# Macaron FFN: sum-of-squares gram passes for the first feed-forward block, the bookkeeping of the halved operand, and the order of the Vector engine's per-step work

A Trainium2 kernel in raw Bass, reviewed for correctness before it was run.

## The reference

~~~python
import numpy as np
import jax
import jax.numpy as jnp
def _softmax(x, axis=-1):
    return jax.nn.softmax(x, axis=axis)
def _gelu(x):
    return jax.nn.gelu(x, approximate=True)
def _silu(x):
    return jax.nn.silu(x)
def _sigmoid(x):
    return jax.nn.sigmoid(x)
def _layernorm(x, axis=-1, eps=1e-05):
    m = jnp.mean(x, axis=axis, keepdims=True)
    v = jnp.var(x, axis=axis, keepdims=True)
    return (x - m) / jnp.sqrt(v + eps)
def _scatter_add(tgt, idx, src, axis=0):
    return tgt.at[idx].add(src)
def _segment_sum(src, seg, n):
    return jax.ops.segment_sum(src, seg, n)
kernel_name = 'mk_macaron_d1_jaxref_r8_368061'
def setup_inputs(seed: int=0):
    np.random.seed(seed)
    _w = jnp.asarray
    def _L0_attn_setup():
        import jax, jax.numpy as jnp
        import numpy as np
        B, T, D = (8, 512, 128)
        def log_g(x):
            return jnp.where(x >= 0, jnp.log(jnp.maximum(x, 0) + 0.5), -jax.nn.softplus(-x))
        key = jax.random.key(seed)
        kx, kf, ki, kh = jax.random.split(key, 4)
        s = 1.0 / np.sqrt(D).astype(np.float32)
        return {'x': jax.random.normal(kx, (B, T, D), dtype=jnp.float32), 'Wf': jax.random.normal(kf, (D, D), dtype=jnp.float32) * s, 'Wi': jax.random.normal(ki, (D, D), dtype=jnp.float32) * s, 'Wh': jax.random.normal(kh, (D, D), dtype=jnp.float32) * s}
    _L0_attn_in = _L0_attn_setup()
    def _L0_ffn_setup():
        import jax, jax.numpy as jnp
        import numpy as np
        EPS = 1e-08
        def _ternary_linear(x, w):
            alpha = jnp.mean(jnp.abs(w))
            w_t = jnp.sign(w) * (jnp.abs(w) > 0.5 * alpha).astype(w.dtype)
            w_q = w + jax.lax.stop_gradient(w_t - w)
            d = x.shape[-1]
            rms = jnp.sqrt(jnp.sum(x * x, axis=-1, keepdims=True)) / jnp.sqrt(jnp.asarray(d, x.dtype))
            x_norm = x / (rms + EPS)
            return jnp.einsum('bsd,fd->bsf', x_norm, w_q)
        key = jax.random.key(seed)
        k1, k2, k3 = jax.random.split(key, 3)
        d_model, d_ff = (128, 512)
        B, S = (4, 512)
        x = jax.random.normal(k1, (B, S, d_model), dtype=jnp.float32)
        w_up = jax.random.normal(k2, (d_ff, d_model), dtype=jnp.float32) * 0.02
        w_down = jax.random.normal(k3, (d_model, d_ff), dtype=jnp.float32) * 0.02
        return {'x': x, 'w_up': w_up, 'w_down': w_down}
    _L0_ffn_in = _L0_ffn_setup()
    _d = {'L0_attn_x': _L0_attn_in['x'], 'L0_attn_Wf': _L0_attn_in['Wf'], 'L0_attn_Wi': _L0_attn_in['Wi'], 'L0_attn_Wh': _L0_attn_in['Wh'], 'L0_ffn_w_up': _L0_ffn_in['w_up'], 'L0_ffn_w_down': _L0_ffn_in['w_down']}
    _x0 = _d['L0_attn_x']
    _d['L0_attn_x'] = jax.random.normal(jax.random.fold_in(jax.random.key(seed), 1), (32, 256, 128), dtype=_x0.dtype)
    del _x0
    return _d
def reference(L0_attn_x, L0_attn_Wf, L0_attn_Wi, L0_attn_Wh, L0_ffn_w_up, L0_ffn_w_down):
    def _L0_attn_ref(x, Wf, Wi, Wh):
        import jax, jax.numpy as jnp
        import numpy as np
        B, T, D = (8, 512, 128)
        def log_g(x):
            return jnp.where(x >= 0, jnp.log(jnp.maximum(x, 0) + 0.5), -jax.nn.softplus(-x))
        log_f = jax.nn.log_sigmoid(jnp.einsum('btd,ed->bte', x, Wf))
        log_i = jax.nn.log_sigmoid(jnp.einsum('btd,ed->bte', x, Wi))
        log_tilde_h = log_g(jnp.einsum('btd,ed->bte', x, Wh))
        b, t, d = x.shape
        log_h0 = jnp.full((b, 1, d), jnp.log(jnp.float32(0.5)), dtype=x.dtype)
        log_values = jnp.concatenate([log_h0, log_i + log_tilde_h], axis=1)
        a_star = jnp.concatenate([jnp.zeros((b, 1, d), x.dtype), jnp.cumsum(log_f, axis=1)], axis=1)
        log_h0_plus_b_star = jax.lax.associative_scan(jnp.logaddexp, log_values - a_star, axis=1)
        log_h = a_star + log_h0_plus_b_star
        return jnp.exp(log_h)[:, 1:]
    def _L0_ffn_ref(x, w_up, w_down):
        import jax, jax.numpy as jnp
        import numpy as np
        EPS = 1e-08
        def _ternary_linear(x, w):
            alpha = jnp.mean(jnp.abs(w))
            w_t = jnp.sign(w) * (jnp.abs(w) > 0.5 * alpha).astype(w.dtype)
            w_q = w + jax.lax.stop_gradient(w_t - w)
            d = x.shape[-1]
            rms = jnp.sqrt(jnp.sum(x * x, axis=-1, keepdims=True)) / jnp.sqrt(jnp.asarray(d, x.dtype))
            x_norm = x / (rms + EPS)
            return jnp.einsum('bsd,fd->bsf', x_norm, w_q)
        h = jax.nn.gelu(_ternary_linear(x, w_up), approximate=False)
        return _ternary_linear(h, w_down)
    x = L0_attn_x
    x = x + 0.5 * _L0_ffn_ref(_layernorm(x, axis=-1), L0_ffn_w_up, L0_ffn_w_down)
    x = x + _L0_attn_ref(_layernorm(x, axis=-1), L0_attn_Wf, L0_attn_Wi, L0_attn_Wh)
    x = x + 0.5 * _L0_ffn_ref(_layernorm(x, axis=-1), L0_ffn_w_up, L0_ffn_w_down)
    return x
_drawn_inputs = setup_inputs
def setup_inputs(seed=0):
    import zlib
    import numpy as np
    out = dict(_drawn_inputs(seed))
    spreads = {}
    factors = {}
    for name, (base, spread) in spreads.items():
        noise = np.random.default_rng([zlib.crc32(name.encode()), seed]).standard_normal(out[name].shape)
        drawn = base * np.exp(spread * noise) if base else spread * noise
        out[name] = jnp.asarray(drawn.astype(out[name].dtype))
    for name, factor in factors.items():
        out[name] = (out[name] * factor).astype(out[name].dtype)
    return out
~~~

## The kernel before

This version passed the check below.

~~~python
from contextlib import ExitStack
import concourse.bass as bass
from concourse import mybir
F32 = mybir.dt.float32
F16 = mybir.dt.float16
BF16 = mybir.dt.bfloat16
ALU = mybir.AluOpType
ACT = mybir.ActivationFunctionType
AXIS = mybir.AxisListType
P = 128
TILES = 4
GT = TILES * P
LN_EPS = 1e-5
RMS_EPS = 1e-8
H_SPLIT = 256.0
XN_SPLIT = 4096.0
POOL_TILES = 2
HALF = P // 2
OFF_DIAGONAL = -float(2 ** 60)
def build_macaron(nc, x_in, w_f, w_i, w_h, w_up, w_down, x_out):
    batch, seq, d = x_in.shape
    dff = w_up.shape[0]
    chunks = dff // P
    tiles = batch * seq // P
    groups = tiles // TILES
    assert d == P and chunks == 4 and GT % seq == 0 and groups % 2 == 0
    x_src = x_in.rearrange("b s d -> (b s) d").rearrange("(n p) d -> p n d", p=P)
    x_dst = x_out.rearrange("b s d -> (b s) d").rearrange("(n p) d -> p n d", p=P)
    with ExitStack() as ctx:
        def sb(name, shape, dt=F32):
            return ctx.enter_context(nc.sbuf_tensor(name, shape, dt))
        def sem(name):
            return ctx.enter_context(nc.semaphore(name))
        X = sb("X", [P, tiles, d])
        ident = sb("ident", [P, P])
        ident16 = sb("ident16", [P, P], BF16)
        off_diag = sb("off_diag", [P, TILES, HALF], BF16)
        ones = sb("ones", [P, P])
        half = sb("half", [P, 4 * TILES])
        minus_half = sb("minus_half", [P, TILES])
        up_raw = sb("up_raw", [P, chunks, d])
        down_raw = sb("down_raw", [P, dff])
        gate_raw = sb("gate_raw", [P, 3, d])
        below = sb("below", [P, dff])
        up_t = sb("up_t", [P, dff])
        down_t = sb("down_t", [P, dff])
        abs_sum = sb("abs_sum", [P, 2])
        limit = sb("limit", [P, 4])
        up_w = sb("up_w", [P, dff], F16)
        down_w = sb("down_w", [P, chunks, d], F16)
        gate_w = sb("gate_w", [P, 3, d])
        st = sb("st", [P, 3, 2, TILES, 6])
        mv = [sb(f"mv{l}", [P, tiles, 3]) for l in range(3)]
        neg_mean = [sb(f"neg_mean{l}", [P, tiles]) for l in range(3)]
        shift = sb("shift", [P, tiles])
        rstd = [sb(f"rstd{l}", [P, tiles]) for l in range(3)]
        var_eps = sb("var_eps", [P, 2, TILES])
        root = [sb(f"root{l}", [P, 2, 2 * TILES, 2]) for l in range(3)]
        den = [sb(f"den{l}", [P, 2, 2 * TILES]) for l in range(3)]
        xn = sb("xn", [P, 2, TILES, d])
        xt_hi = sb("xt_hi", [P, 2, GT], F16)
        xt_lo = sb("xt_lo", [P, 2, GT], F16)
        h_hi = sb("h_hi", [P, 2, chunks, GT], F16)
        h_lo = sb("h_lo", [P, 2, chunks, GT], F16)
        h_half = sb("h_half", [P, 2, chunks, GT], F16)
        square_junk = sb("square_junk", [P, 2, TILES, P], BF16)
        ssq = sb("ssq", [P, 2, TILES])
        rms = sb("rms", [P, 2, TILES])
        rms_den = sb("rms_den", [P, 2, TILES])
        y_scale = sb("y_scale", [P, 2, TILES])
        xt = sb("xt", [P, 2, GT])
        sig_h = sb("sig_h", [P, 2, GT])
        sig_i = sb("sig_i", [P, 2, GT])
        cand = sb("cand", [P, 2, GT])
        inject = sb("inject", [P, 2, GT])
        hidden = sb("hidden", [P, 2, GT])
        T = ctx.enter_context(nc.psum_tensor("T", [P, GT], F32))
        G = ctx.enter_context(nc.psum_tensor("G", [P, TILES, P], F32))
        U01 = ctx.enter_context(nc.psum_tensor("U01", [P, 2, GT], F32))
        U23 = ctx.enter_context(nc.psum_tensor("U23", [P, 2, GT], F32))
        Y = ctx.enter_context(nc.psum_tensor("Y", [P, 2, TILES, d], F32))
        U = [U01, U23]
        Z = [[U01[:, 0, :], U01[:, 1, :], U23[:, 0, :]],
             [U23[:, 1, :], Y[:, 0].rearrange("p t d -> p (t d)"), Y[:, 1].rearrange("p t d -> p (t d)")]]
        O = G
        x_loaded = [sem(f"x_loaded{g}") for g in range(groups)]
        x_stored = sem("x_stored")
        w_up_loaded, w_down_loaded, w_gate_loaded = sem("w_up_loaded"), sem("w_down_loaded"), sem("w_gate_loaded")
        consts_set, ident_zero = sem("consts_set"), sem("ident_zero")
        wsum_done, wtotal_done, limit_done = sem("wsum_done"), sem("wtotal_done"), sem("limit_done")
        mask_done = sem("mask_done")
        below_done, ternary_done = sem("below_done"), sem("ternary_done")
        w_turned, w_taken = sem("w_turned"), sem("w_taken")
        stats_done = [sem(f"stats_done{l}") for l in range(3)]
        mv_done = [sem(f"mv_done{l}") for l in range(3)]
        var_set = [sem(f"var_set{l}") for l in range(3)]
        root_done = [sem(f"root_done{l}") for l in range(3)]
        den_done = [sem(f"den_done{l}") for l in range(3)]
        rstd_done = [sem(f"rstd_done{l}") for l in range(3)]
        shift_done, xn_act_ready = sem("shift_done"), sem("xn_act_ready")
        xn_ready, xt_ready, xt_taken, hi_ready = sem("xn_ready"), sem("xt_ready"), sem("xt_taken"), sem("hi_ready")
        up_ready, gelu_done = sem("up_ready"), sem("gelu_done")
        h_hi_done, h_lo_done, h_half_done = sem("h_hi_done"), sem("h_lo_done"), sem("h_half_done")
        gram_done, ssq_done, rms_ready = sem("gram_done"), sem("ssq_done"), sem("rms_ready")
        rms_den_done, y_scale_done = sem("rms_den_done"), sem("y_scale_done")
        down_done, ffn_added = sem("down_done"), sem("ffn_added")
        gate_ready, sig_done, cand_done = sem("gate_ready"), sem("sig_done"), sem("cand_done")
        inject_done, scan_done = sem("inject_done"), sem("scan_done")
        turned_back, rnn_added = sem("turned_back"), sem("rnn_added")
        block = ctx.enter_context(nc.Block())
        def cols(g, n=TILES):
            return slice(g * TILES, g * TILES + n)
        def links(l):
            singles = 4 if l == 0 else groups
            return [(l, g, 1) for g in range(singles)] + [(l, g, 2) for g in range(singles, groups, 2)]
        def link_of(l, g):
            return next(i for i, (_, first, n) in enumerate(links(l)) if first <= g < first + n)
        def by_both(n):
            return groups + 2 <= n < 2 * groups
        def of_ffn(F):
            return F % groups
        @block.sync
        def _(sp):
            for g in range(groups):
                if g == 2:
                    sp.wait_ge(w_up_loaded, 16)
                    sp.wait_ge(w_down_loaded, 16)
                sp.dma_start(X[:, cols(g), :], x_src[:, cols(g), :]).then_inc(x_loaded[g], 16)
            for g in range(groups):
                sp.wait_ge(ffn_added, groups + g + 1)
                sp.dma_start(x_dst[:, cols(g), :], X[:, cols(g), :]).then_inc(x_stored, 16)
            sp.wait_ge(x_stored, 16 * groups)
        @block.gpsimd
        def _(pool):
            eng = nc.gpsimd
            eng.memset(ident[:], 0.0).then_inc(ident_zero, 1)
            eng.memset(ones[:], 1.0).then_inc(consts_set, 1)
            eng.memset(half[:], 0.5).then_inc(consts_set, 1)
            eng.memset(minus_half[:], -0.5).then_inc(consts_set, 1)
            pool.wait_ge(ident_zero, 1)
            eng.affine_select(out=ident[:], in_=ident[:], compare_op=ALU.not_equal, fill=1.0, base=0,
                              pattern=[[-1, P]], channel_multiplier=1).then_inc(consts_set, 1)
            def gram_constants():
                eng.memset(ident16[:], 0.0).then_inc(ident_zero, 1)
                eng.memset(off_diag[:], OFF_DIAGONAL).then_inc(ident_zero, 1)
                pool.wait_ge(ident_zero, 3)
                eng.affine_select(out=ident16[:], in_=ident16[:], compare_op=ALU.not_equal, fill=1.0, base=0,
                                  pattern=[[-1, P]], channel_multiplier=1).then_inc(consts_set, 1)
                for n in range(2):
                    eng.affine_select(out=off_diag[:], in_=off_diag[:], compare_op=ALU.not_equal, fill=0.0, base=-n * HALF,
                                      pattern=[[0, TILES], [-1, HALF]], channel_multiplier=1).then_inc(mask_done, 1)
                    pool.wait_ge(mask_done, n + 1)
            def ln_roots(i, l, first, n):
                w, par = n * TILES, i % 2
                pool.wait_ge(mv_done[l], i + 1)
                eng.tensor_scalar(mv[l][:, cols(first, w), 2], mv[l][:, cols(first, w), 1], RMS_EPS ** 2, LN_EPS * RMS_EPS ** 2,
                                  ALU.mult, ALU.add).then_inc(var_set[l], 1)
                eng.tensor_scalar(neg_mean[l][:, cols(first, w)], mv[l][:, cols(first, w), 0], -1.0, 1.0,
                                  ALU.mult, ALU.mult).then_inc(var_set[l], 1)
                pool.wait_ge(var_set[l], 2 * (i + 1))
                eng.tensor_tensor(root[l][:, par, 0:w, :], mv[l][:, cols(first, w), 1:3], half[:, 0:2 * w].rearrange("p (t e) -> p t e", e=2),
                                  ALU.pow).then_inc(root_done[l], 1)
                pool.wait_ge(root_done[l], i + 1)
                eng.tensor_tensor(den[l][:, par, 0:w], root[l][:, par, 0:w, 0], root[l][:, par, 0:w, 1],
                                  ALU.add).then_inc(den_done[l], 1)
            def rnn_scales(g):
                pool.wait_ge(var_set[1], 2 * (g + 1))
                eng.tensor_tensor(rstd[1][:, cols(g)], var_eps[:, g % 2, :], minus_half[:],
                                  ALU.pow).then_inc(rstd_done[1], 1)
                pool.wait_ge(rstd_done[1], g + 1)
                eng.tensor_tensor(shift[:, cols(g)], neg_mean[1][:, cols(g)], rstd[1][:, cols(g)],
                                  ALU.mult).then_inc(shift_done, 1)
            def norm(n):
                l, g = divmod(n, groups)
                pool.wait_ge(rstd_done[l], link_of(l, g) + 1)
                if n >= 2:
                    pool.wait_ge(xt_ready, n - 1)
                for t in range(POOL_TILES if by_both(n) else TILES):
                    c = g * TILES + t
                    m = eng.tensor_scalar(xn[:, n % 2, t, :], X[:, c, :], neg_mean[l][:, c:c + 1], rstd[l][:, c:c + 1],
                                          ALU.add, ALU.mult)
                m.then_inc(xn_ready, 1)
            def rms_step(F):
                par = F % 2
                pool.wait_ge(ssq_done, F + 1)
                eng.tensor_tensor(rms[:, par, :], ssq[:, par, :], half[:, 0:TILES], ALU.pow).then_inc(rms_ready, 1)
                pool.wait_ge(rms_ready, F + 1)
                eng.tensor_scalar(rms_den[:, par, :], rms[:, par, :], 2.0 * ((1.0 if F < groups else 2.0) / dff) ** 0.5, 2.0 * H_SPLIT * RMS_EPS,
                                  ALU.mult, ALU.add).then_inc(rms_den_done, 1)
            def inject_step(g):
                pool.wait_ge(cand_done, g + 1)
                pool.wait_ge(sig_done, 3 * g + 2)
                if g >= 2:
                    pool.wait_ge(scan_done, g - 1)
                eng.tensor_tensor(inject[:, g % 2, :], sig_i[:, g % 2, :], cand[:, g % 2, :], ALU.mult).then_inc(inject_done, 1)
            gram_constants()
            ln_roots(0, *links(0)[0])
            norm(0)
            ln_roots(1, *links(0)[1])
            norm(1)
            ln_roots(2, *links(0)[2])
            for s in range(0, 3 * groups):
                k, r, q = s, s - groups, s - 2 * groups
                if 0 <= k - 2 < groups:
                    rms_step(k - 2)
                if 0 <= q - 2 < groups:
                    rms_step(q - 2 + groups)
                if s + 2 < 3 * groups:
                    norm(s + 2)
                if 0 <= r < groups:
                    inject_step(r)
                if 0 <= s - 13 < groups:
                    rnn_scales(s - 13)
                if k == 0:
                    ln_roots(3, *links(0)[3])
                if k + 4 < groups and k % 2 == 1:
                    ln_roots(link_of(0, k + 3), *links(0)[link_of(0, k + 3)])
                if 0 <= s - 28 < groups:
                    ln_roots(link_of(2, s - 28), *links(2)[link_of(2, s - 28)])
            rms_step(2 * groups - 2)
            rms_step(2 * groups - 1)
        @block.scalar
        def _(act):
            eng = nc.scalar
            eng.dma_start(up_raw[:], w_up.rearrange("(c p) d -> p c d", p=P)).then_inc(w_up_loaded, 16)
            eng.dma_start(down_raw[:], w_down).then_inc(w_down_loaded, 16)
            for n, w in enumerate((w_h, w_i, w_f)):
                eng.dma_start(gate_raw[:, n, :], w).then_inc(w_gate_loaded, 16)
            act.preload_act_table(ACT.Gelu)
            def high_part(F):
                n = F if F < groups else F + groups
                act.wait_ge(xt_ready, n + 1)
                if F >= 2:
                    act.wait_ge(up_ready, 2 * F - 2)
                eng.mul(xt_hi[:, F % 2, :], T[:], XN_SPLIT).then_inc(hi_ready, 1)
            def rnn_moments(g):
                act.wait_ge(mv_done[1], g + 1)
                if g >= 2:
                    act.wait_ge(rstd_done[1], g - 1)
                eng.activation(var_eps[:, g % 2, :], mv[1][:, cols(g), 1], ACT.Copy, bias=LN_EPS).then_inc(var_set[1], 1)
                eng.mul(neg_mean[1][:, cols(g)], mv[1][:, cols(g), 0], -1.0).then_inc(var_set[1], 1)
            def norm_tile(n, t):
                g = n - groups
                act.wait_ge(shift_done, g + 1)
                act.wait_ge(xt_ready, n - 1)
                c = g * TILES + t
                eng.activation(xn[:, n % 2, t, :], X[:, c, :], ACT.Identity, bias=shift[:, c:c + 1],
                               scale=rstd[1][:, c:c + 1]).then_inc(xn_act_ready, 1)
            def gelu(F, part):
                act.wait_ge(up_ready, 2 * F + part + 1)
                eng.activation(U[part][:], U[part][:], ACT.Gelu, scale=1.0 / XN_SPLIT).then_inc(gelu_done, 1)
            def h_high(F, part):
                act.wait_ge(gelu_done, 2 * F + part + 1)
                if F >= 2:
                    act.wait_ge(down_done, F - 1)
                eng.mul(h_hi[:, F % 2, 2 * part:2 * part + 2, :], U[part][:], H_SPLIT).then_inc(h_hi_done, 1)
            def copy_turned(g):
                act.wait_ge(xt_ready, groups + g + 1)
                if g >= 2:
                    act.wait_ge(gate_ready, 3 * (g - 1))
                eng.copy(xt[:, g % 2, :], T[:]).then_inc(xt_taken, 1)
            def gate(g, n):
                act.wait_ge(gate_ready, 3 * g + n + 1)
                if n == 1 and g >= 2:
                    act.wait_ge(inject_done, g - 1)
                out = (sig_h[:, g % 2, :], sig_i[:, g % 2, :], Z[g % 2][2])[n]
                eng.activation(out, Z[g % 2][n], ACT.Sigmoid).then_inc(sig_done, 1)
            def turned(n):
                if groups <= n < 2 * groups:
                    copy_turned(n - groups)
                elif n < 3 * groups:
                    high_part(n if n < groups else n - groups)
            def sum_squares(F):
                act.wait_ge(gram_done, F + 1)
                if F >= 2:
                    act.wait_ge(rms_ready, F - 1)
                for t in range(TILES):
                    m = eng.activation(square_junk[:, F % 2, t, 0:HALF], G[:, t, 0:HALF], ACT.Relu, accum_out=ssq[:, F % 2, t:t + 1])
                m.then_inc(ssq_done, 1)
            def ffn(F, n_next):
                gelu(F, 0)
                turned(n_next)
                h_high(F, 0)
                gelu(F, 1)
                h_high(F, 1)
                if F not in (0, groups):
                    sum_squares(F - 1)
            act.wait_ge(w_turned, 1)
            eng.copy(up_w[:], Y[:, 0].rearrange("p t d -> p (t d)")).then_inc(w_taken, 1)
            high_part(0)
            act.wait_ge(w_turned, 2)
            eng.copy(gate_w[:], G[:, 0:3, :]).then_inc(w_taken, 1)
            for k in range(groups):
                if k == 1:
                    act.wait_ge(w_turned, 3)
                    eng.copy(down_w[:], Y[:, 1]).then_inc(w_taken, 1)
                ffn(k, k + 1)
                if k >= 12:
                    rnn_moments(k - 12)
            act.preload_act_table(ACT.Sigmoid)
            for r in range(groups):
                turned(groups + r + 1)
                gate(r, 0)
                if by_both(groups + r + 2):
                    norm_tile(groups + r + 2, 2)
                gate(r, 1)
                if by_both(groups + r + 2):
                    norm_tile(groups + r + 2, 3)
                gate(r, 2)
                if r == 0:
                    sum_squares(groups - 1)
                if r + 4 < groups:
                    rnn_moments(r + 4)
            act.preload_act_table(ACT.Gelu)
            for k in range(groups):
                ffn(groups + k, 2 * groups + k + 1)
            sum_squares(2 * groups - 1)
        @block.tensor
        def _(pe):
            pe.wait_ge(consts_set, 4)
            pe.wait_ge(wsum_done, 2)
            pe.matmul(G[:, 0, 0:2], ones[:], abs_sum[:], start=True, stop=True).then_inc(wtotal_done, 1)
            pe.wait_ge(ternary_done, 1)
            for c in range(chunks):
                m = pe.transpose(Y[:, 0, c, :], up_t[:, c * P:(c + 1) * P], ident[:])
            m.then_inc(w_turned, 1)
            def turn(n):
                pe.wait_ge(xn_ready, n + 1)
                if by_both(n):
                    pe.wait_ge(xn_act_ready, 2 * (n - groups - 1))
                if n >= 1:
                    pe.wait_ge(xt_taken, n)
                for t in range(TILES):
                    m = pe.transpose(T[:, t * P:(t + 1) * P], xn[:, n % 2, t, :], ident[:])
                m.then_inc(xt_ready, 1)
            def up(F, part):
                n = F if F < groups else F + groups
                if part == 0:
                    pe.wait_ge(xt_taken, n + 1)
                if F == 0:
                    pe.wait_ge(w_taken, 1)
                elif F == groups:
                    pe.wait_ge(sig_done, 3 * groups - 4 + 2 * part)
                    pe.wait_ge(cand_done, groups - 1 + part)
                    if part == 1:
                        pe.wait_ge(scan_done, groups - 1)
                else:
                    pe.wait_ge(h_lo_done, 2 * F + part - 1)
                for c in range(2):
                    f0 = (2 * part + c) * P
                    pe.matmul(U[part][:, c, :], up_w[:, f0:f0 + P], xt_hi[:, F % 2, :], start=True, stop=False)
                    m = pe.matmul(U[part][:, c, :], up_w[:, f0:f0 + P], xt_lo[:, F % 2, :], start=False, stop=True)
                m.then_inc(up_ready, 1)
            def gram(F):
                par = F % 2
                pe.wait_ge(h_lo_done, 2 * F + 2)
                if F >= groups:
                    pe.wait_ge(h_half_done, 2 * (F - groups) + 2)
                if F == 0:
                    pe.wait_ge(consts_set, 5)
                    pe.wait_ge(mask_done, 2)
                    pe.wait_ge(w_taken, 2)
                elif F == groups:
                    pe.wait_ge(rnn_added, groups)
                if F >= 1:
                    pe.wait_ge(ssq_done, F)
                for n in range(2):
                    pe.matmul(G[n * HALF:(n + 1) * HALF, :, 0:HALF], ident16[:, n * HALF:(n + 1) * HALF], off_diag[:],
                              start=True, stop=False, tile_position=(0, n * HALF))
                for t in range(TILES):
                    for c in range(chunks):
                        last = t == TILES - 1 and c == chunks - 1
                        for left, right in ((h_hi, h_hi), (h_hi, h_lo), (h_lo, h_hi)) if F < groups else ((h_hi, h_half), (h_hi, h_lo)):
                            for n in range(2):
                                i = slice(t * P + n * HALF, t * P + (n + 1) * HALF)
                                m = pe.matmul(G[n * HALF:(n + 1) * HALF, t, 0:HALF], left[:, par, c, i], right[:, par, c, i],
                                              start=False, stop=last and (left is h_lo if F < groups else right is h_lo), tile_position=(0, n * HALF))
                m.then_inc(gram_done, 1)
            def down(F):
                par = F % 2
                if F == 0:
                    pe.wait_ge(w_taken, 3)
                if F >= 2:
                    pe.wait_ge(ffn_added, F - 1)
                for t in range(TILES):
                    for c in range(chunks):
                        for part in (h_hi, h_lo):
                            m = pe.matmul(Y[:, par, t, :], part[:, par, c, t * P:(t + 1) * P], down_w[:, c, :],
                                          start=(c == 0 and part is h_hi), stop=(c == chunks - 1 and part is h_lo))
                m.then_inc(down_done, 1)
            def gates(g):
                pe.wait_ge(xt_taken, groups + g + 1)
                if g >= 2:
                    pe.wait_ge(cand_done, g - 1)
                    pe.wait_ge(sig_done, 3 * (g - 1))
                    pe.wait_ge(scan_done, g - 1)
                elif g == 0:
                    pe.wait_ge(h_lo_done, 2 * groups)
                for n in range(3):
                    if g == 1 and n >= 1:
                        pe.wait_ge(ffn_added, groups - 2 + n)
                    pe.matmul(Z[g % 2][n], gate_w[:, n, :], xt[:, g % 2, :], start=True, stop=True).then_inc(gate_ready, 1)
            def turn_back(g):
                pe.wait_ge(scan_done, g + 1)
                if g == 0:
                    pe.wait_ge(ssq_done, groups)
                else:
                    pe.wait_ge(rnn_added, g)
                for t in range(TILES):
                    m = pe.transpose(O[:, t, :], hidden[:, g % 2, t * P:(t + 1) * P], ident[:])
                m.then_inc(turned_back, 1)
            turn(0)
            pe.wait_ge(w_gate_loaded, 48)
            pe.wait_ge(limit_done, 1)
            for n in range(3):
                m = pe.transpose(G[:, n, :], gate_raw[:, n, :], ident[:])
            m.then_inc(w_turned, 1)
            up(0, 0)
            turn(1)
            up(0, 1)
            pe.wait_ge(ternary_done, 2)
            for c in range(chunks):
                m = pe.transpose(Y[:, 1, c, :], down_t[:, c * P:(c + 1) * P], ident[:])
            m.then_inc(w_turned, 1)
            for k in range(1, groups):
                up(k, 0)
                turn(k + 1)
                up(k, 1)
                gram(k - 1)
                down(k - 1)
            for r in range(groups):
                turn(groups + r + 1)
                gates(r)
                if r >= 1:
                    turn_back(r - 1)
                if r == 0:
                    gram(groups - 1)
                    down(groups - 1)
            up(groups, 0)
            turn(2 * groups + 1)
            up(groups, 1)
            turn_back(groups - 1)
            for k in range(1, groups):
                up(groups + k, 0)
                if k + 1 < groups:
                    turn(2 * groups + k + 1)
                up(groups + k, 1)
                gram(groups + k - 1)
                down(groups + k - 1)
            gram(2 * groups - 1)
            down(2 * groups - 1)
        @block.vector
        def _(dve):
            vec = nc.vector
            def weight_sum(n):
                dve.wait_ge((w_up_loaded, w_down_loaded)[n], 16)
                vec.tensor_reduce(abs_sum[:, n:n + 1], down_raw[:] if n else up_raw[:].rearrange("p c d -> p (c d)"),
                                  AXIS.X, ALU.add, apply_absolute_value=True).then_inc(wsum_done, 1)
            def weight_limits():
                dve.wait_ge(wtotal_done, 1)
                for n in range(2):
                    for sign in range(2):
                        m = vec.tensor_scalar(limit[:, 2 * n + sign:2 * n + sign + 1], G[:, 0, n:n + 1],
                                              (0.5 if sign == 0 else -0.5) / (dff * d), None, ALU.mult)
                m.then_inc(limit_done, 1)
                dve.wait_ge(limit_done, 1)
            def ternary_below(n, raw):
                if n:
                    dve.wait_ge(ternary_done, n)
                vec.tensor_scalar(below[:], raw, limit[:, 2 * n + 1:2 * n + 2], None, ALU.is_lt).then_inc(below_done, 1)
            def ternary(n, raw, out):
                dve.wait_ge(below_done, n + 1)
                vec.scalar_tensor_tensor(out=out[:], in0=raw, scalar=limit[:, 2 * n:2 * n + 1], in1=below[:],
                                         op0=ALU.is_gt, op1=ALU.subtract).then_inc(ternary_done, 1)
            def stats(l, g):
                dve.wait_ge(x_loaded[g], 16)
                for t in range(TILES):
                    m = vec.bn_stats(st[:, l, g % 2, t, :], X[:, g * TILES + t, :])
                m.then_inc(stats_done[l], 1)
            def mean_var(l, g):
                dve.wait_ge(stats_done[l], g + 1)
                for t in range(TILES):
                    m = vec.bn_aggr(mv[l][:, g * TILES + t, 0:2], st[:, l, g % 2, t, :])
                _, first, n = links(l)[link_of(l, g)]
                if g == first + n - 1:
                    m.then_inc(mv_done[l], 1)
            def scales(i, l, first, n):
                dve.wait_ge(den_done[l], i + 1)
                vec.reciprocal(rstd[l][:, cols(first, n * TILES)], den[l][:, i % 2, 0:n * TILES]).then_inc(rstd_done[l], 1)
            def low_part(F):
                dve.wait_ge(hi_ready, F + 1)
                vec.scalar_tensor_tensor(out=xt_lo[:, F % 2, :], in0=T[:], scalar=XN_SPLIT, in1=xt_hi[:, F % 2, :],
                                         op0=ALU.mult, op1=ALU.subtract).then_inc(xt_taken, 1)
            def h_low(F, part):
                dve.wait_ge(h_hi_done, 2 * F + part + 1)
                vec.scalar_tensor_tensor(out=h_lo[:, F % 2, 2 * part:2 * part + 2, :], in0=U[part][:], scalar=H_SPLIT,
                                         in1=h_hi[:, F % 2, 2 * part:2 * part + 2, :],
                                         op0=ALU.mult, op1=ALU.subtract).then_inc(h_lo_done, 1)
            def h_halves(F, part):
                if F < groups:
                    return
                dve.wait_ge(h_hi_done, 2 * F + part + 1)
                if F >= groups + 2:
                    dve.wait_ge(gram_done, F - 1)
                vec.tensor_scalar(h_half[:, F % 2, 2 * part:2 * part + 2, :], h_hi[:, F % 2, 2 * part:2 * part + 2, :],
                                  0.5, None, ALU.mult).then_inc(h_half_done, 1)
            def scale_y(F):
                dve.wait_ge(rms_den_done, F + 1)
                vec.reciprocal(y_scale[:, F % 2, :], rms_den[:, F % 2, :]).then_inc(y_scale_done, 1)
            def add_ffn(F):
                dve.wait_ge(y_scale_done, F + 1)
                dve.wait_ge(down_done, F + 1)
                for t in range(TILES):
                    xt_ = X[:, of_ffn(F) * TILES + t, :]
                    m = vec.scalar_tensor_tensor(out=xt_, in0=Y[:, F % 2, t, :], scalar=y_scale[:, F % 2, t:t + 1], in1=xt_,
                                                 op0=ALU.mult, op1=ALU.add)
                m.then_inc(ffn_added, 1)
            def candidate(g):
                dve.wait_ge(sig_done, 3 * g + 1)
                if g >= 2:
                    dve.wait_ge(inject_done, g - 1)
                vec.scalar_tensor_tensor(out=cand[:, g % 2, :], in0=Z[g % 2][0], scalar=0.5, in1=sig_h[:, g % 2, :],
                                         op0=ALU.add, op1=ALU.max).then_inc(cand_done, 1)
            def scan(g):
                dve.wait_ge(inject_done, g + 1)
                dve.wait_ge(sig_done, 3 * g + 3)
                if g >= 2:
                    dve.wait_ge(turned_back, g - 1)
                for b in range(GT // seq):
                    part = slice(b * seq, (b + 1) * seq)
                    m = vec.tensor_tensor_scan(hidden[:, g % 2, part], Z[g % 2][2][:, part], inject[:, g % 2, part],
                                               0.5, ALU.mult, ALU.add)
                m.then_inc(scan_done, 1)
            def add_rnn(g):
                dve.wait_ge(turned_back, g + 1)
                vec.tensor_tensor(X[:, cols(g), :], O[:], X[:, cols(g), :], ALU.add).then_inc(rnn_added, 1)
            later = [(l, g, t) for l in (1, 2) for g in range(groups) for t in range(TILES)]
            def later_stats(s):
                room = 0 if s < 3 else 2 if s < groups - 4 else 6 if s < groups else 4 if s < 2 * groups else 2
                for _ in range(min(room, len(later))):
                    l, g, t = later.pop(0)
                    if t == 0:
                        dve.wait_ge(ffn_added if l == 1 else rnn_added, g + 1)
                    m = vec.bn_stats(st[:, l, g % 2, t, :], X[:, g * TILES + t, :])
                    if t == TILES - 1:
                        m.then_inc(stats_done[l], 1)
                        mean_var(l, g)
            def finish_ffn(k, q):
                for j, E in ((k - 2, k - 2), (q - 2, groups + q - 2)):
                    if 0 <= j < groups:
                        scale_y(E)
                        add_ffn(E)
            stats(0, 0)
            mean_var(0, 0)
            weight_sum(0)
            weight_sum(1)
            weight_limits()
            ternary_below(0, up_raw[:].rearrange("p c d -> p (c d)"))
            scales(0, *links(0)[0])
            ternary(0, up_raw[:].rearrange("p c d -> p (c d)"), up_t)
            stats(0, 1)
            mean_var(0, 1)
            stats(0, 2)
            mean_var(0, 2)
            low_part(0)
            scales(1, *links(0)[1])
            ternary_below(1, down_raw[:])
            ternary(1, down_raw[:], down_t)
            stats(0, 3)
            mean_var(0, 3)
            scales(2, *links(0)[2])
            for s in range(0, 3 * groups + 2):
                k, r, q = s, s - groups, s - 2 * groups
                F = k if k < groups else groups + q
                in_ffn = 0 <= k < groups or 0 <= q < groups
                if k + 4 < groups:
                    stats(0, k + 4)
                    mean_var(0, k + 4)
                if k + 3 < groups and k >= 2 and k % 2 == 0:
                    scales(link_of(0, k + 2), *links(0)[link_of(0, k + 2)])
                if 0 <= s - 29 < groups:
                    scales(s - 29, *links(2)[s - 29])
                if 0 <= r - 1 < groups:
                    scan(r - 1)
                if not in_ffn:
                    finish_ffn(k, q)
                if 0 <= r < groups:
                    candidate(r)
                if r == groups - 1:
                    low_part(groups)
                if in_ffn:
                    if F + 1 not in (groups, 2 * groups):
                        low_part(F + 1)
                    h_low(F, 0)
                    h_halves(F, 0)
                    finish_ffn(k, q)
                    h_low(F, 1)
                    h_halves(F, 1)
                later_stats(s)
                if 0 <= r - 1 < groups:
                    add_rnn(r - 1)
                if k == 0:
                    scales(3, *links(0)[3])
def kernel(**inputs):
    import numpy as np
    import concourse.bacc as bacc
    from concourse.bass_utils import run_bass_kernel_spmd as run
    names = ["L0_attn_x", "L0_attn_Wf", "L0_attn_Wi", "L0_attn_Wh", "L0_ffn_w_up", "L0_ffn_w_down"]
    nc = bacc.Bacc("TRN2", target_bir_lowering=False, num_devices=1)
    arrays, args = {}, []
    for name in names:
        a = np.ascontiguousarray(inputs[name])
        arrays[f"in_{name}"] = a
        args.append(nc.dram_tensor(f"in_{name}", a.shape, mybir.dt.from_np(a.dtype), kind="ExternalInput").ap())
    out = nc.dram_tensor("out_x", arrays["in_L0_attn_x"].shape, F32, kind="ExternalOutput").ap()
    build_macaron(nc, *args, out)
    return run(nc, [arrays], core_ids=[0]).results[0]["out_x"]
~~~

## The change

The first feed-forward block computes each row's sum of squares with three gram products (hi·hi, hi·lo, lo·hi). The change moves odd groups of that block to the cheaper form the last block already uses, hi·(hi/2) + hi·lo with a doubled scale, so that TensorE does a third less gram work there and the Vector engine pays one extra halving per part. Even groups keep three products, which shares the load between the two engines. The Vector engine also finishes both halves of the current group's low part before it adds an older group's result, so that TensorE gets its operands sooner.

~~~diff
--- before.py
+++ after.py
@@ -116,8 +116,12 @@
         def link_of(l, g):
             return next(i for i, (_, first, n) in enumerate(links(l)) if first <= g < first + n)
         def by_both(n):
             return groups + 2 <= n < 2 * groups
+        def three_pass(F):
+            return F < groups and F % 2 == 0
+        def halves_before(F):
+            return 2 * sum(not three_pass(f) for f in range(F))
         def of_ffn(F):
             return F % groups
         @block.sync
         def _(sp):
@@ -184,9 +188,9 @@
                 par = F % 2
                 pool.wait_ge(ssq_done, F + 1)
                 eng.tensor_tensor(rms[:, par, :], ssq[:, par, :], half[:, 0:TILES], ALU.pow).then_inc(rms_ready, 1)
                 pool.wait_ge(rms_ready, F + 1)
-                eng.tensor_scalar(rms_den[:, par, :], rms[:, par, :], 2.0 * ((1.0 if F < groups else 2.0) / dff) ** 0.5, 2.0 * H_SPLIT * RMS_EPS,
+                eng.tensor_scalar(rms_den[:, par, :], rms[:, par, :], 2.0 * ((1.0 if three_pass(F) else 2.0) / dff) ** 0.5, 2.0 * H_SPLIT * RMS_EPS,
                                   ALU.mult, ALU.add).then_inc(rms_den_done, 1)
             def inject_step(g):
                 pool.wait_ge(cand_done, g + 1)
                 pool.wait_ge(sig_done, 3 * g + 2)
@@ -353,10 +357,10 @@
                 m.then_inc(up_ready, 1)
             def gram(F):
                 par = F % 2
                 pe.wait_ge(h_lo_done, 2 * F + 2)
-                if F >= groups:
-                    pe.wait_ge(h_half_done, 2 * (F - groups) + 2)
+                if not three_pass(F):
+                    pe.wait_ge(h_half_done, halves_before(F) + 2)
                 if F == 0:
                     pe.wait_ge(consts_set, 5)
                     pe.wait_ge(mask_done, 2)
                     pe.wait_ge(w_taken, 2)
@@ -369,13 +373,13 @@
                               start=True, stop=False, tile_position=(0, n * HALF))
                 for t in range(TILES):
                     for c in range(chunks):
                         last = t == TILES - 1 and c == chunks - 1
-                        for left, right in ((h_hi, h_hi), (h_hi, h_lo), (h_lo, h_hi)) if F < groups else ((h_hi, h_half), (h_hi, h_lo)):
+                        for left, right in ((h_hi, h_hi), (h_hi, h_lo), (h_lo, h_hi)) if three_pass(F) else ((h_hi, h_half), (h_hi, h_lo)):
                             for n in range(2):
                                 i = slice(t * P + n * HALF, t * P + (n + 1) * HALF)
                                 m = pe.matmul(G[n * HALF:(n + 1) * HALF, t, 0:HALF], left[:, par, c, i], right[:, par, c, i],
-                                              start=False, stop=last and (left is h_lo if F < groups else right is h_lo), tile_position=(0, n * HALF))
+                                              start=False, stop=last and (left is h_lo if three_pass(F) else right is h_lo), tile_position=(0, n * HALF))
                 m.then_inc(gram_done, 1)
             def down(F):
                 par = F % 2
                 if F == 0:
@@ -496,12 +500,12 @@
                 vec.scalar_tensor_tensor(out=h_lo[:, F % 2, 2 * part:2 * part + 2, :], in0=U[part][:], scalar=H_SPLIT,
                                          in1=h_hi[:, F % 2, 2 * part:2 * part + 2, :],
                                          op0=ALU.mult, op1=ALU.subtract).then_inc(h_lo_done, 1)
             def h_halves(F, part):
-                if F < groups:
+                if three_pass(F):
                     return
                 dve.wait_ge(h_hi_done, 2 * F + part + 1)
-                if F >= groups + 2:
+                if F >= 2:
                     dve.wait_ge(gram_done, F - 1)
                 vec.tensor_scalar(h_half[:, F % 2, 2 * part:2 * part + 2, :], h_hi[:, F % 2, 2 * part:2 * part + 2, :],
                                   0.5, None, ALU.mult).then_inc(h_half_done, 1)
             def scale_y(F):
@@ -592,11 +596,11 @@
                     if F + 1 not in (groups, 2 * groups):
                         low_part(F + 1)
                     h_low(F, 0)
                     h_halves(F, 0)
-                    finish_ffn(k, q)
                     h_low(F, 1)
                     h_halves(F, 1)
+                    finish_ffn(k, q)
                 later_stats(s)
                 if 0 <= r - 1 < groups:
                     add_rnn(r - 1)
                 if k == 0:
~~~

## The check

The check is the build for the chip, then a run in the instruction-level simulator with its race detector on. The run must end, and the outputs must be finite and agree with the reference within bounds. The ways it can end:

A. it passes
B. a data race: two accesses to the same memory (SBUF, PSUM or DRAM) that nothing orders, a PSUM bank conflict among them
C. a semaphore race: a wait that different increments can meet, or an increment or clear that is not ordered with a wait and can change what the wait sees
D. deadlock or hang: instructions wait on each other for ever, whether the build finds the cycle, the simulator stops, or the run times out
E. NaN or inf turns up in an output or on the way
F. wrong values: finite, but they differ from the reference by more than the check allows
G. a read of memory that was never written or still holds another tile's data, or an access out of bounds
H. the build refuses the kernel: no space, an operand or instruction that the hardware rules do not allow, or a check of the builder such as low-precision accumulation
I. the chip stops the program with an error

## The review, before the run

Sizes: 8192 rows, 64 tiles, `groups` = 16. `three_pass` holds for F = 0, 2, …, 14. The halved form is used for F = 1, 3, …, 15 and 16..31.

**Counts of `h_half_done`.** Each halved F adds two increments. `halves_before(F) + 2` gives 2 for F=1, 4 for F=3, 16 for F=15 and 18 for F=16. This matches the DVE's program order. Safe.

**Reuse of `h_half`.** A write at F waits for `gram_done >= F - 1`, so gram(F-2), the last possible reader of that slot, is done. F=1 is the first use of slot 1. PE issues gram(F-2) before up(F,0), so the wait cannot form a cycle. Safe.

**Numerics.** The diagonal becomes hi²/2 + hi·lo, half of the three-pass sum. The scale in `rms_step` and the product list both switch on `three_pass`. The `stop` flag falls on the last product in both forms. Halving fp16 is exact except for subnormals. Safe.

**Deadlock from the moved `finish_ffn(k, q)`.** h_low(F,1) needs up(F,1). The PE work ahead of that includes down(F-2), which needs only add_ffn(F-4), from an earlier DVE step. Nothing before h_low(F,1) needs add_ffn(F-2). `later_stats` still follows `finish_ffn`. Safe.

**Y, X, G, ssq, h_hi/h_lo.** down(F) waits for `ffn_added`, gram(F) for `ssq_done`, sum_squares(F) for `rms_ready`, and h_high(F) for `down_done`. All are explicit and unaffected by the move.

**`rms_den`, the place with the least trust.** Pool's rms_step(F) writes `rms_den[:, par, :]`. The DVE's scale_y(F-2) reads the same slot. Pool waits only for `ssq_done >= F + 1` and its own `rms_ready`, never for `y_scale_done`. The write-after-read order was therefore always indirect.

Before the change, scale_y(F-2) stood in DVE step s=F ahead of h_low(F,1). The chain was h_low(F,1) → `h_lo_done >= 2F+2` → gram(F) → sum_squares(F) → rms_step(F). Now scale_y(F-2) comes after h_low(F,1) and h_halves(F,1). Neither `h_lo_done` nor `h_half_done` covers it.

Other chains remain for some trips:
- Odd F up to 11: Pool's norm(F+3) needs `scales` from DVE step F+1, which follows the read.
- Even F up to 10: Pool's `ln_roots` at s=F+1 needs mean_var(0, F+5) from DVE step F+1.
- F=15: inject_step(0) needs candidate(0) from DVE step 16.

F=12 has none of these:
- rms_step(12) runs at Pool s=14, and scale_y(10) is in DVE step 12.
- At s=13 Pool runs norm(15). Its `scales` for pair (14,15) is at the start of DVE step 12, before the read.
- `ln_roots` is off at s=13, since 17 < 16 is false.
- rnn_scales(0) goes back to `mv_done[1] >= 1`, from DVE step 4.
- `ssq_done >= 13` comes from ACT's ffn(13). That needs turn(14) (`xt_taken >= 14`, low_part(13), before the read) and up(13,1) and gram(12) (`h_lo_done >= 26`, before the read). It also needs down(11) (`ffn_added >= 10`, DVE step 11).
- `ffn_added >= 11` is waited for by down(12), which PE issues after gram(12).

So nothing orders the DVE's read of `rms_den[:, 0, :]` in scale_y(10) against Pool's write in rms_step(12). F=13 and F=14 are alike.

The last block repeats it. For F=18, rms_step(18) against scale_y(16) has only low_part(19), `scales(5)`, h_low(18,1) and h_halves(18,1) behind it. All of these precede the read in DVE step 34.

In simulated time the reciprocal will very likely run well before the Pool write, so the values should stay right. A detector that follows semaphores should still report the pair. The engines run independent streams, as the Trainium skill's architecture page says, so only a semaphore chain can order them.

A 0.13, B 0.80, C 0.02, D 0.02, E 0.005, F 0.015, G 0.005, H 0.003, I 0.002.

Forecast: B.

## The result

The version failed with a data race.

~~~text
RaceCondition: Single-core race (core 0)
WRITE(rms_den) without proper synchronization with prior op READ(rms_den) which is DVE instruction #285, but this WRITE is only synchronized with DVE instructions through #284.
Prior Instruction I-6567 : DVE Reciprocal wait:S[rms_den_done]>=11 out=[dt.float32@y_scale_set:[[8, 128], [1, 4]]] in=[dt.float32@rms_den_set:[[8, 128], [1, 4]]]  update:S[y_scale_done]++1
Current Instruction I-342 :  PL TensorScalarPtr wait:S[rms_ready]>=13 out=[dt.float32@rms_den_set:[[8, 128], [1, 4]]] in=[dt.float32@rms_set:[[8, 128], [1, 4]], 0.08838834764831845, 0.00000512] op0=AluOpType.mult reverse0=False op1=AluOpType.add reverse1=False apply_transpose=False is_tensor_scalar_addr=False is_scalar_tensor_tensor=False is_tensor_tensor_scan=False negate_second_output=False  update:S[rms_den_done]++1
~~~

## The repair

A later version passed the same check. Against the failing version:

~~~diff
--- before.py
+++ after.py
@@ -66,7 +66,7 @@
         square_junk = sb("square_junk", [P, 2, TILES, P], BF16)
         ssq = sb("ssq", [P, 2, TILES])
         rms = sb("rms", [P, 2, TILES])
-        rms_den = sb("rms_den", [P, 2, TILES])
+        rms_den = sb("rms_den", [P, 4, TILES])
         y_scale = sb("y_scale", [P, 2, TILES])
         xt = sb("xt", [P, 2, GT])
         sig_h = sb("sig_h", [P, 2, GT])
@@ -189,7 +189,7 @@
                 pool.wait_ge(ssq_done, F + 1)
                 eng.tensor_tensor(rms[:, par, :], ssq[:, par, :], half[:, 0:TILES], ALU.pow).then_inc(rms_ready, 1)
                 pool.wait_ge(rms_ready, F + 1)
-                eng.tensor_scalar(rms_den[:, par, :], rms[:, par, :], 2.0 * ((1.0 if three_pass(F) else 2.0) / dff) ** 0.5, 2.0 * H_SPLIT * RMS_EPS,
+                eng.tensor_scalar(rms_den[:, F % 4, :], rms[:, par, :], 2.0 * ((1.0 if three_pass(F) else 2.0) / dff) ** 0.5, 2.0 * H_SPLIT * RMS_EPS,
                                   ALU.mult, ALU.add).then_inc(rms_den_done, 1)
             def inject_step(g):
                 pool.wait_ge(cand_done, g + 1)
@@ -510,7 +510,7 @@
                                   0.5, None, ALU.mult).then_inc(h_half_done, 1)
             def scale_y(F):
                 dve.wait_ge(rms_den_done, F + 1)
-                vec.reciprocal(y_scale[:, F % 2, :], rms_den[:, F % 2, :]).then_inc(y_scale_done, 1)
+                vec.reciprocal(y_scale[:, F % 2, :], rms_den[:, F % 4, :]).then_inc(y_scale_done, 1)
             def add_ffn(F):
                 dve.wait_ge(y_scale_done, F + 1)
                 dve.wait_ge(down_done, F + 1)
~~~

## Which parts matter

Each of these was run through the same check:

- only the part of the repair at lines 69 to 69 (from `rms_den = sb("rms_den", [P, 2, TILES])`) of the failing version: failed with a data race, as before
- only the part of the repair at lines 192 to 192 (from `eng.tensor_scalar(rms_den[:, par, :], rms[:, par, :], 2.0 * ((1.0 if t`) of the failing version: was refused by the build ("IndexError: index 2 for dimension 1 is out of range [0, 2) for [128, 2, 4]. Note bass does not support negative indexing. /   line 620, in kernel: build_macaron(nc, *args, out) /   line 137, in build_macaron: @block.gpsimd")
- only the part of the repair at lines 513 to 513 (from `vec.reciprocal(y_scale[:, F % 2, :], rms_den[:, F % 2, :]).then_inc(y_`) of the failing version: was refused by the build ("IndexError: index 2 for dimension 1 is out of range [0, 2) for [128, 2, 4]. Note bass does not support negative indexing. /   line 456, in build_macaron: @block.vector /   line 602, in _: finish_ffn(k, q)")
- the repair without its part at lines 69 to 69 (from `rms_den = sb("rms_den", [P, 2, TILES])`) of the failing version: was refused by the build ("IndexError: index 2 for dimension 1 is out of range [0, 2) for [128, 2, 4]. Note bass does not support negative indexing. /   line 620, in kernel: build_macaron(nc, *args, out) /   line 137, in build_macaron: @block.gpsimd")
- the repair without its part at lines 192 to 192 (from `eng.tensor_scalar(rms_den[:, par, :], rms[:, par, :], 2.0 * ((1.0 if t`) of the failing version: read memory that it had not written, or went out of bounds ("RuntimeError: Attempt to read data for sbuf tensor rms_den (id: 51) accessed memory that's uninitialized")
- the repair without its part at lines 513 to 513 (from `vec.reciprocal(y_scale[:, F % 2, :], rms_den[:, F % 2, :]).then_inc(y_`) of the failing version: failed with a data race, as before

## Why

**The fault.** `rms_den` has two slots. Pool's `rms_step(F)` writes slot `F % 2`, and the DVE's `scale_y(F)` reads it. So `rms_step(F)` overwrites what `scale_y(F - 2)` reads. In `rms_step` Pool waits only for `ssq_done >= F + 1` and for its own `rms_ready`. It never waits for `y_scale_done`, the semaphore that the read itself increments. The write-after-read order was always borrowed from a longer chain.

The line that broke the chain is the moved `finish_ffn(k, q)`. Before the change it stood between `h_low(F, 0)` and `h_low(F, 1)`. The read then preceded the second increment of `h_lo_done`. `gram(F)` waits for that increment, `sum_squares(F)` waits for gram, and `rms_step(F)` waits for `ssq_done`. After the change the read follows both `h_low(F, 1)` and `h_halves(F, 1)`, so no wait of `gram(F)` covers it.

**The message, counted out.** `rms_den_done >= 11` is `scale_y(10)`, and `rms_ready >= 13` is `rms_step(12)`. Both use slot 0. Counting DVE instructions from one:

- The code ahead of the loop has 46.
- Steps 0 to 11 have 12, 13, 17, 20, 23, 20, 23, 20, 23, 20, 23 and 20, which reaches 280.
- In step 12, `scales` is 281, `low_part(13)` is 282, `h_low(12, 0)` is 283 and `h_low(12, 1)` is 284. `h_halves` returns at once because `three_pass(12)` holds.
- `scale_y(10)` is 285.

The tool says the write is ordered after DVE instructions through #284, and #285 is the read. The last ordered instruction is therefore `h_low(12, 1)`, which `gram(12)` awaits through `h_lo_done >= 26`.

Earlier groups escape by accident. For odd F from 3 to 11, `norm(F + 3)` waits for `scales` from DVE step F + 1. For even F from 2 to 10, `ln_roots` waits for `mean_var(0, F + 5)` from step F + 1. At F = 12 neither is left, because `k + 4 < groups` is false at Pool trip 13 and `norm(15)` uses `scales` from the start of step 12.

**The repair.** It gives `rms_den` four slots and indexes it with `F % 4` on both sides. `rms_step(F)` then overwrites what `scale_y(F - 4)` read. In the first block that read is in DVE step F - 2, well before `h_low(F, 1)` in step F. For F = 20 the read of group 16 is in step 34 and `h_low(20, 1)` is in step 36. The gram chain covers the pair again, so this is a cure and not a way of silencing the detector.

All three lines are needed, as the runs of the parts show:

- The larger buffer alone still races, since both sides still use two slots.
- The writer's index alone, the reader's index alone, or both without the larger buffer are refused at index 2.
- Without the writer's new index, the reader meets memory that was never written.
- Without the reader's new index, the race stays. `scale_y(10)` reads slot 0, and `rms_step(12)` writes `12 % 4`, which is also slot 0.

The repair leaves `three_pass`, `halves_before` and the `h_half` waits as they are, and the repaired version passes with them.

**What is not settled.** No run has the move alone, or the three-pass change alone. The tool reports one pair. That F = 13, 14 and 18 are unordered as well rests on reading the code. Adding `pool.wait_ge(y_scale_done, F - 1)` in `rms_step` for `F >= 2` would name the order directly, but it was not run.

## On a chip

The Trainium skill's "Trainium Architecture — The Big Picture" says that the engines run in parallel and synchronize only through semaphores, so the chip has nothing either that holds this Pool write behind the DVE read. If the write came first, group 10 would be scaled with group 12's divisor. By the code, the write must still wait for `gram(12)` and `sum_squares(12)`, while the read comes right after `h_low(12, 1)`, so the overtaking is unlikely; no chip run is shown.

## The review in hindsight

The review named the buffer, the pair of trips and the cause. The deciding step was to ask what held Pool back from `rms_den`, and to answer "Pool waits only for `ssq_done >= F + 1` and its own `rms_ready`, never for `y_scale_done`". It then followed the indirect chain to `h_lo_done` and saw that the moved call now stood behind it.

It did not stop at the first trips. It set aside the groups that other chains still order, such as `norm(F+3)` and `ln_roots`, and found F = 12 as the first with none left. The tool's `rms_ready >= 13` and `rms_den_done >= 11` are exactly `rms_step(12)` and `scale_y(10)`. Its remark that the values would likely be right, while a detector that follows semaphores would still object, also kept it from choosing wrong values. The evidence shows no real flaw in the step that decided it.

## What to carry to other kernels

When a call is moved within one engine's stream, list every buffer that it reads and find the wait that lets another engine write that buffer again. If that wait is on a semaphore incremented by some other instruction, check that the read still comes before that instruction; if the read is a DMA's, its place in the stream does not show that it has finished, and its own completion semaphore is the one to look for. Test the last trips of a loop separately, because prefetch waits that ordered the earlier trips by accident run out there. Where more slots are to cure such a race, check that writer, reader and buffer size change together, and that a wait then covers the older read of the slot that is overwritten.
